# Router logits recomputed from fp16 half pairs: scaled gate blocks, split attention outputs, their schedule slots and a smaller DMA scratch

A Trainium2 kernel in raw Bass, reviewed for correctness before it was run.

## The reference

~~~python
import numpy as np
import jax
import jax.numpy as jnp
def _softmax(x, axis=-1):
    return jax.nn.softmax(x, axis=axis)
def _gelu(x):
    return jax.nn.gelu(x, approximate=True)
def _silu(x):
    return jax.nn.silu(x)
def _sigmoid(x):
    return jax.nn.sigmoid(x)
def _layernorm(x, axis=-1, eps=1e-05):
    m = jnp.mean(x, axis=axis, keepdims=True)
    v = jnp.var(x, axis=axis, keepdims=True)
    return (x - m) / jnp.sqrt(v + eps)
def _scatter_add(tgt, idx, src, axis=0):
    return tgt.at[idx].add(src)
def _segment_sum(src, seg, n):
    return jax.ops.segment_sum(src, seg, n)
kernel_name = 'mk_xattn_ffn_d1_seqx_r4_d0751e'
def setup_inputs(seed: int=0):
    np.random.seed(seed)
    _w = jnp.asarray
    def _rec_inputs():
        import jax
        import jax.numpy as jnp
        _rk = jax.random.key(seed)
        x = -0.000125 + 0.9999 * jax.random.normal(jax.random.fold_in(_rk, 1), (16, 256, 256), jnp.float32)
        _lenS = 256 - jax.random.randint(jax.random.fold_in(_rk, 7), (16,), 0, max(1, 256 // 4) + 1, jnp.int32)
        _lenS2 = 256 - jax.random.randint(jax.random.fold_in(_rk, 8), (16,), 0, max(1, 256 // 4) + 1, jnp.int32)
        _ctx_1024P = jax.random.normal(jax.random.fold_in(_rk, 11), (16, 16, 256), jnp.float32)
        _ctx_1024c = jax.random.dirichlet(jax.random.fold_in(_rk, 511), 0.3 * jnp.ones((16,), jnp.float32), (16, 256))
        _ctx_1024t = jnp.einsum('bsk,bkd->bsd', _ctx_1024c, _ctx_1024P)
        _ctx_1024t = _ctx_1024t * jax.lax.rsqrt(jnp.mean(jnp.square(_ctx_1024t)) + 1e-12) * 0.953939
        ctx_1024 = -1.52775e-05 + 0.999936 * (_ctx_1024t + 0.3 * jax.random.normal(jax.random.fold_in(_rk, 611), (16, 256, 256), jnp.float32))
        return (x, ctx_1024)
    x, ctx_1024 = _rec_inputs()
    def _L0_xattn_setup():
        import jax, jax.numpy as jnp
        import numpy as np
        import math
        NHEADS = 16
        CAUSAL = True
        NEG_INF = -1e+18
        key = jax.random.key(seed)
        kq, kk, kv = jax.random.split(key, 3)
        B, S, D = (4, 2048, 256)
        q = jax.random.normal(kq, (B, S, D), dtype=jnp.float32)
        k = jax.random.normal(kk, (B, S, D), dtype=jnp.float32)
        v = jax.random.normal(kv, (B, S, D), dtype=jnp.float32)
        return {'q': q, 'k': k, 'v': v}
    _L0_xattn_all = _L0_xattn_setup()
    _L0_xattn_in = {k: v for k, v in _L0_xattn_all.items() if k in ()}
    del _L0_xattn_all
    def _L0_ffn_setup():
        import jax, jax.numpy as jnp
        import numpy as np
        B, S, D, H, E = (4, 512, 256, 1024, 8)
        key = jax.random.key(seed)
        ks = jax.random.split(key, 8)
        s_d = 1.0 / np.sqrt(D)
        s_h = 1.0 / np.sqrt(H)
        return {'x': jax.random.normal(ks[0], (B, S, D), dtype=jnp.float32), 'gate_w': jax.random.uniform(ks[1], (E, D), jnp.float32, -s_d, s_d), 'gate_b': jax.random.uniform(ks[2], (E,), jnp.float32, -s_d, s_d), 'w1': jax.random.uniform(ks[3], (E, H, D), jnp.float32, -s_d, s_d), 'b1': jax.random.uniform(ks[4], (E, H), jnp.float32, -s_d, s_d), 'w2': jax.random.uniform(ks[5], (E, D, H), jnp.float32, -s_h, s_h), 'b2': jax.random.uniform(ks[6], (E, D), jnp.float32, -s_h, s_h)}
    _L0_ffn_all = _L0_ffn_setup()
    _L0_ffn_in = {k: v for k, v in _L0_ffn_all.items() if k in ('gate_w', 'gate_b', 'w1', 'b1', 'w2', 'b2')}
    del _L0_ffn_all
    return {'x': x, 'ctx_1024': ctx_1024, 'L0_ffn_gate_w': _L0_ffn_in['gate_w'], 'L0_ffn_gate_b': _L0_ffn_in['gate_b'], 'L0_ffn_w1': _L0_ffn_in['w1'], 'L0_ffn_b1': _L0_ffn_in['b1'], 'L0_ffn_w2': _L0_ffn_in['w2'], 'L0_ffn_b2': _L0_ffn_in['b2']}
def reference(x, ctx_1024, L0_ffn_gate_w, L0_ffn_gate_b, L0_ffn_w1, L0_ffn_b1, L0_ffn_w2, L0_ffn_b2):
    import jax
    import jax.numpy as jnp
    def _L0_xattn_ref(q, k, v):
        import jax, jax.numpy as jnp
        import numpy as np
        import math
        NHEADS = 16
        CAUSAL = True
        NEG_INF = -1e+18
        B, S, D = q.shape
        hd = D // NHEADS
        qh = q.reshape(B, S, NHEADS, hd)
        kh = k.reshape(B, S, NHEADS, hd)
        vh = v.reshape(B, S, NHEADS, hd)
        scores = jnp.einsum('bsqd,bskd->bsqk', qh, kh) / math.sqrt(hd)
        if CAUSAL:
            mask = jnp.tril(jnp.ones((NHEADS, NHEADS), dtype=bool))
            scores = jnp.where(mask, scores, jnp.asarray(NEG_INF, scores.dtype))
        attn = jax.nn.softmax(scores, axis=-1)
        out = jnp.einsum('bsqk,bskd->bsqd', attn, vh)
        return out.reshape(B, S, D)
    def _L0_ffn_ref(x, gate_w, gate_b, w1, b1, w2, b2):
        import jax, jax.numpy as jnp
        import numpy as np
        B, S, D, H, E = (4, 512, 256, 1024, 8)
        b, s, d = x.shape
        xf = x.reshape(-1, d)
        logits = xf @ gate_w.T + gate_b
        top1 = jnp.argmax(logits, axis=-1)
        out = jnp.zeros_like(xf)
        n_experts = w1.shape[0]
        for e in range(n_experts):
            h = jax.nn.relu(xf @ w1[e].T + b1[e])
            y = h @ w2[e].T + b2[e]
            out = out + jnp.where((top1 == e)[:, None], y, jnp.zeros((), y.dtype))
        return out.reshape(b, s, d)
    x = x + _L0_xattn_ref(_layernorm(x, axis=-1), ctx_1024, ctx_1024)
    x = x + _L0_ffn_ref(_layernorm(x, axis=-1), L0_ffn_gate_w, L0_ffn_gate_b, L0_ffn_w1, L0_ffn_b1, L0_ffn_w2, L0_ffn_b2)
    return x
_drawn_inputs = setup_inputs
def setup_inputs(seed=0):
    import zlib
    import numpy as np
    out = dict(_drawn_inputs(seed))
    spreads = {}
    factors = {'L0_ffn_b1': 5.159, 'L0_ffn_b2': 4.053}
    for name, (base, spread) in spreads.items():
        noise = np.random.default_rng([zlib.crc32(name.encode()), seed]).standard_normal(out[name].shape)
        drawn = base * np.exp(spread * noise) if base else spread * noise
        out[name] = jnp.asarray(drawn.astype(out[name].dtype))
    for name, factor in factors.items():
        out[name] = (out[name] * factor).astype(out[name].dtype)
    return out
~~~

## The kernel before

This version passed the check below.

Parts that the change does not touch are left out, as marked.

~~~python
from contextlib import ExitStack
import numpy as np
import concourse.bass as bass
from concourse import mybir
F32 = mybir.dt.float32
F16 = mybir.dt.float16
BF16 = mybir.dt.bfloat16
I32 = mybir.dt.int32
U8 = mybir.dt.uint8
ALU = mybir.AluOpType
ACT = mybir.ActivationFunctionType
AX_X = mybir.AxisListType.X
P = 128
HEADS = 16
EPS = 1e-5
MASKED = -4e18
W_SCALE = 64.0
G = 8
CT = 256
SKIPPED_ROW = 1 << 20
TIMES = {
    "SP": {
# ... lines 23 to 60 left out
            24968, 25005, 25428, 25465, 25903, 25940, 26528, 26565, 27073, 27110, 27601, 27638, 28129, 28166,
            28722, 28759, 29185, 29222, 29849, 29886, 30286, 30323, 30798, 30835, 31442, 31479, 31904, 31941,
            32498, 32535, 32960, 32997, 33553, 33590, 34016, 34053, 34610, 34647, 35072, 35109, 35716, 35753,
            36178, 36215, 36772, 36809, 37234, 37271, 37827, 37864, 38290, 38327, 38884, 38921, 39346, 39383,
            39990, 40027, 40452, 40489, 41045, 41082, 41505, 41542
        ),
        "fill": (26178, 26598, 26787, 27144, 27672, 28200, 28295, 28792),
    },
    "ACT": {
        "weights": (
            984, 1105, 1692, 1753, 1940, 2136, 2452, 2583, 3053, 3252, 3376, 3778, 3840, 4158, 4540, 4849, 5002,
            5438, 5829, 5891, 5952, 6149, 6537, 6856, 7355, 7556, 7811, 7872, 7994, 8235, 9072, 9133, 9373,
            9434, 9839, 10100, 10444, 10581, 10783, 10844, 11569, 11691, 11752, 11813, 12064, 12348, 12409,
            12531, 13959, 14355, 14673, 14735, 17855, 18034, 18616, 19635, 19894, 20256, 20318, 20379, 20545,
            20861, 20944, 21028
        ),
        "keys": (
            1045, 3438, 4282, 5131, 6267, 7295, 8409, 9701, 10723, 11630, 12593, 14177, 14961, 16065, 17010,
            18208
# ... lines 80 to 199 left out
            26463, 26502, 27041, 27080, 27569, 27608, 28097, 28136, 28654, 28694, 29153, 29192, 29781, 29820,
            30238, 30277, 30766, 30805, 31373, 31413, 31872, 31911, 32429, 32469, 32928, 32967, 33485, 33525,
            33984, 34023, 34541, 34581, 35040, 35079, 35647, 35687, 36146, 36185, 36703, 36743, 37202, 37241,
            37759, 37799, 38258, 38297, 38815, 38855, 39314, 39353, 39921, 39961, 40420, 40459, 40977, 41017,
            41476, 41515, 42004, 42043, 42532, 42571, 42824, 42864
        ),
        "counts": (26166,),
    },
    "POOL": {
        "constants": (85, 155, 283),
        "tables": (399,),
        "zeros": (468, 938),
        "statistics": (1439, 2555, 5011, 8584),
        "values": (
            1698, 4164, 5444, 6481, 7531, 8742, 9889, 10990, 12024, 13085, 14183, 15251, 16375, 17606, 18565,
            19378
        ),
        "queries": (
            1946, 2341, 3195, 4287, 5581, 6155, 7301, 8128, 9659, 10587, 11383, 12354, 13965, 14676, 16254,
# ... lines 219 to 337 left out
def xattn_moe_kernel(nc, x, x_t, x_r, k_t, v_t, gate_w, gate_b, w1, b1, w2, b2, out):
    T, D = x.shape
    E = gate_b.shape[1]
    H = w1.shape[2] * P // D
    HD = D // HEADS
    KD, KH = D // P, H // P
    NT = T // P
    NG = NT // G
    NTILES = NT + E - 1
    STRIDE = T + 2 * P
    ROW = D + 4
    HALF = 512
    SCALE = 1.0 / float(np.sqrt(HD))
    WC = 512
    CHUNKS = 2 * E * KD * H // WC
    assert KD * H == KH * D
    NC = T // CT
    CG = NC // NG
    UNITS = CT // 64
    BLK = CT // 8
    CW = BLK * HEADS
    SPARE = E * P
    sorted_rows = nc.dram_tensor("sorted_rows", [E * STRIDE + SPARE, ROW], F32).ap()
    stack = ExitStack()
    with stack:
        def sb(name, shape, dt=F32):
            return stack.enter_context(nc.sbuf_tensor(name, shape, dt))
        def ps(name):
            return stack.enter_context(nc.psum_tensor(name, [P, HALF], F32))
        def sem(name):
            return stack.enter_context(nc.semaphore(name))
        ident = sb("ident", [P, P])
        sel = sb("sel", [P, 8, HD])
        turn_of = sb("turn_of", [P, 8])
        unit_of = sb("unit_of", [P, P // 8])
        mask_q = sb("mask_q", [P, P], BF16)
        mask_k = sb("mask_k", [P, HEADS], BF16)
        before = sb("before", [P, P], BF16)
        ones_bf = sb("ones_bf", [P, P], BF16)
        first_wins = sb("first_wins", [P, E])
        region = sb("region", [P, E])
        gate_bd = sb("gate_bd", [P, HEADS, 8, E])
        owner = sb("owner", [P, 8])
        gate_b_sb = sb("gate_b_sb", [P, E])
        SLOT = 4 * KD * H
        arena = sb("arena", [P, (E + 2) * SLOT], F16)
        HI_1, LO_1, BOTH_2 = [n * KD * H for n in range(3)]
        WIDE, PER_EXPERT = E - 2, 2 * KD * H // WC
        def of_expert(e, n=1):
            return arena[:, e * SLOT:(e + n) * SLOT]
        staged = of_expert(4, 2).bitcast(F32).rearrange("p (g b d) -> p g b d", g=NG, b=G)
# ... lines 389 to 401 left out
        assert BLK * P * 2 == SLOT and HD == HEADS
        SLOT_BLOCKS = BLK // 2
        diagonals = of_expert(E - 1, 3).rearrange("p (b m u a) -> p b m u a", m=8 * HEADS, u=2, a=2)
        q_bd = diagonals[:, 2 * SLOT_BLOCKS:], diagonals[:, 0:SLOT_BLOCKS]
        v_bd = [q_bd[0] if i == NC - 2 else diagonals[:, SLOT_BLOCKS:2 * SLOT_BLOCKS] for i in range(NC)]
        v_flat, q_flat = of_expert(E), of_expert(E + 1)
        rowmax = sb("rowmax", [P, BLK])
        inverse = sb("inverse", [P, BLK])
        o_sb = sb("o_sb", [P, P, HD])
        pay = sb("pay", [P, G, ROW])
        bn6 = sb("bn6", [P, G, 6])
        bn2 = sb("bn2", [P, G, 2])
        gate_sum = sb("gate_sum", [P, E])
        eighths = a_sb[:, 2 * P:3 * P]
        gate_sb = a_sb[:, 3 * P:4 * P]
        route = sb("route", [P, 3, G * E])
        top = sb("top", [P, 2, G])
        onehot = sb("onehot", [P, NG, G, E], BF16)
        seen = sb("seen", [P, NG + 1, E], BF16)
# ... lines 421 to 423 left out
        SHARED, SLOTS = 8, 24
        STAGES = ((0, 9, 1), (9, 8, 2), (17, NTILES - 17, 3))
# ... lines 426 to 445 left out
        FR, XB = 6, 3
# ... lines 447 to 464 left out
        LG, RK, CN = lg_bank[:, 0:G * E], lg_bank[:, G * E:2 * G * E], lg_bank[:, 2 * G * E:2 * G * E + E]
# ... lines 466 to 482 left out
        IDENT, MASK, BEFORE, MINUS_HALF = 2, 6, 8, 9
        TABLES = 2 + 2 * E + SHARED + 2
        SLOT_TABLES = 5
        s_w_hi, s_w_lo = sem("s_w_hi"), sem("s_w_lo")
        s_select = sem("s_select")
        s_xbn, s_xvar, s_xrstd, s_xshift, s_spread, s_stats, s_scaled = [sem(n) for n in
            ("s_xbn", "s_xvar", "s_xrstd", "s_xshift", "s_spread", "s_stats", "s_scaled")]
        s_q, s_q_hi, s_q_lo, s_k_hi, s_k_lo, s_v_hi, s_v_lo = [sem(n) for n in
            ("s_q", "s_q_hi", "s_q_lo", "s_k_hi", "s_k_lo", "s_v_hi", "s_v_lo")]
        s_qk, s_max, s_minus_max, s_exp, s_row_sum, s_inverse, s_a, s_turned, s_a_hi, s_a_lo, s_pv, s_o = [
            sem(n) for n in ("s_qk", "s_max", "s_minus_max", "s_exp", "s_row_sum", "s_inverse", "s_a",
                             "s_turned", "s_a_hi", "s_a_lo", "s_pv", "s_o")]
        s_o_t, s_x1, s_bn, s_var1, s_rstd1, s_ln1, s_logits, s_eighths, s_gate_cols, s_gate_sum, s_gate_bd = [sem(n) for n in
            ("s_o_t", "s_x1", "s_bn", "s_var1", "s_rstd1", "s_ln1", "s_logits", "s_eighths", "s_gate_cols", "s_gate_sum", "s_gate_bd")]
        s_hot, s_seen, s_ranked, s_slot, s_tail = [sem(n) for n in ("s_hot", "s_seen", "s_ranked", "s_slot", "s_tail")]
        s_plan, s_planned, s_packed, s_digit, s_lists, s_count, s_filler = [sem(n) for n in
            ("s_plan", "s_planned", "s_packed", "s_digit", "s_lists", "s_count", "s_filler")]
        PLAN = 19
        s_xn2, s_x2_hi, s_x2_lo = [sem(n) for n in ("s_xn2", "s_x2_hi", "s_x2_lo")]
        s_xt = [sem(f"s_xt{n}") for n in range(XB)]
        s_up, s_h_in, s_h_hi, s_h_lo = [sem(n) for n in ("s_up", "s_h_in", "s_h_hi", "s_h_lo")]
        s_x2, s_down, s_y = [sem(n) for n in ("s_x2", "s_down", "s_y")]
        stage_of = {j: n for n, (first, count, _) in enumerate(STAGES) for j in range(first, first + count)}
        def place_of(j):
            return stage_of[j], j - STAGES[stage_of[j]][0]
        LATER = 3
# ... lines 509 to 545 left out
        PADDED = [1] * (E - 1) + [NTILES - NT]
# ... lines 547 to 560 left out
        def _(eng):
            sp = Line(eng)
            def small_inputs():
                yield
                eng.dma_start(gate_sb, gate_w).then_inc(s_gate, 16)
                eng.dma_start(gate_b_sb[:], bass.AP(tensor=gate_b.tensor, offset=gate_b.offset, ap=[[0, P], [1, E]])
                              ).then_inc(s_gate, 16)
# ... lines 568 to 581 left out
            def load_v():
                for i in range(NC):
                    yield
                    sp.wait_ge(s_v_lo, i)
                    eng.dma_start(v_in[:], vt_v[i]).then_inc(s_vin, 16)
            def load_residual():
                for i in range(NC):
                    yield
                    sp.wait_ge(s_o_t, 4 * (i // CG))
                    sp.wait_ge(s_logits, i // CG)
                    eng.dma_start(o_sb[:, i % CG * BLK:(i % CG + 1) * BLK, :], xr_v[:, i]).then_inc(s_xr[i % CG], 16)
            def load_experts():
                for m in range(WIDE * PER_EXPERT // 2):
                    e, c = m // 4, m % 4
                    yield
                    sp.wait_ge(s_w_hi, 2 * (m - 3))
                    if e == 3:
                        sp.wait_ge(s_xbn, 2 * G + G)
                    if e == 4:
# ... lines 601 to 708 left out
        def _(eng):
# ... lines 710 to 741 left out
            def spread():
                for i in range(NC):
# ... lines 744 to 756 left out
                    for n in range(8 - LATER, 8):
                        if n > 8 - LATER:
                            yield
                        spread_part(eng, i, n)
            def turned_rows():
                for g in range(NG):
                    for n in range(4):
                        yield
                        act.wait_ge(s_o_t, 4 * g + n + 1)
                        act.wait_ge(s_scatter[0], 8 * G * g)
                        act.wait_ge(s_scatter[1], 8 * G * g)
                        eng.copy(pay[:, :, 0:D].rearrange("p b (q d) -> p b q d", d=HD)[:, :, 4 * n:4 * n + 4, :],
                                 tr_bank[:].rearrange("p (q b d) -> p b q d", q=4, b=G)).then_inc(s_x1, 1)
            def exponentials():
                for i in range(NC):
                    yield
                    act.wait_ge(s_minus_max, i + 1)
                    eng.activation(a_sb[:], a_sb[:], ACT.Exp, scale=SCALE).then_inc(s_exp, 1)
                    yield
                    act.wait_ge(s_turned, i + 1)
                    act.wait_ge(s_pv, i)
                    eng.copy(a_hl[:, :, 0, :], at_bank[:].rearrange("p (n q) -> p n q", q=HEADS)).then_inc(s_a_hi, 1)
            def weights():
                for n in range(CHUNKS):
# ... lines 781 to 784 left out
                    if e == E - 1:
                        act.wait_ge(s_qk, NC)
                    eng.activation(hi, src, ACT.Copy, scale=W_SCALE).then_inc(s_w_hi, 1)
            def expert_inputs():
                for j in range(NTILES):
# ... lines 790 to 797 left out
                    if j >= 2:
                        act.wait_ge(s_xt[(j - 2) % XB], 16 * ((j - 2) // XB + 1))
                    eng.copy(x2_hl[:, j % 2, 0:D], xn2).then_inc(s_x2_hi, 1)
            def relus():
                for j in range(NTILES):
                    for c in range(H // HALF):
                        yield
                        act.wait_ge(s_h_in, 2 * j + c + 1)
                        act.wait_ge(s_down, j - 1)
                        act.wait_ge(s_w_lo, CHUNKS if j else 0)
                        eng.activation(h_hi[j % 2][:, c * HALF:(c + 1) * HALF], h_in[:, c], ACT.Relu).then_inc(s_h_hi, 1)
            weave(TIMES["ACT"], spread_first_queries=spread_first_queries(), spread=spread(), queries=queries(),
                  keys=keys(), values=values(), turned_rows=turned_rows(), exponentials=exponentials(),
                  weights=weights(), expert_inputs=expert_inputs(), relus=relus())
        @block.vector
        def _(eng):
            dve = Line(eng)
            def constants():
                yield
                eng.memset(q_flat.bitcast(F32), 0.0).then_inc(s_zero_0, 1)
                yield
                dve.wait_ge(s_const, IDENT)
                eng.tensor_reduce(turn_of[:], ident[:].rearrange("p (u t) -> p t u", t=8), AX_X,
                                  ALU.add).then_inc(s_select, 1)
                eng.tensor_reduce(unit_of[:], ident[:].rearrange("p (u t) -> p u t", t=8), AX_X,
                                  ALU.add).then_inc(s_select, 1)
                dve.wait_ge(s_select, 1)
                eng.tensor_reduce(owner[:], ident[:].rearrange("p (t d) -> p t d", t=8), AX_X, ALU.add).then_inc(s_select, 1)
                eng.tensor_copy(sel[:], turn_of[:].unsqueeze(2).to_broadcast([P, 8, HD])).then_inc(s_select, 1)
                yield
                dve.wait_ge(s_gate_cols, 1)
                eng.tensor_reduce(gate_sum[:], tr_bank[:, 0:P].rearrange("p (h e) -> p e h", e=E), AX_X,
                                  ALU.add).then_inc(s_gate_sum, 1)
                yield
                dve.wait_ge(s_select, 3)
                dve.wait_ge(s_gate, 32)
                eng.tensor_tensor(gate_bd[:], gate_sb.rearrange("p (h e) -> p h e", e=E).unsqueeze(2)
                                  .to_broadcast([P, HEADS, 8, E]), owner[:].unsqueeze(1).unsqueeze(3)
                                  .to_broadcast([P, HEADS, 8, E]), ALU.mult).then_inc(s_gate_bd, 1)
                yield
                eng.memset(seen[:, 0, :], 0.0).then_inc(s_table, 1)
                eng.memset(done[:], 0.0).then_inc(s_table, 1)
                eng.memset(endless[:], 0.0).then_inc(s_table, 1)
                for n in range(E):
                    eng.memset(first_wins[:, n:n + 1], float(E - n)).then_inc(s_table, 1)
                    eng.memset(region[:, n:n + 1], float(n * STRIDE)).then_inc(s_table, 1)
                digit = digit_of[:].rearrange("p (m n) e -> p m n e", n=SHARED)
                for n in range(SHARED):
# ... lines 846 to 849 left out
                eng.tensor_tensor(digit_of[:], digit_of[:], at_expert[:].unsqueeze(1).to_broadcast([1, SLOTS, E]),
                                  ALU.mult).then_inc(s_digit, 1)
            def statistics():
                for g in range(NG):
# ... lines 854 to 864 left out
                    dve.wait_ge(s_xbn, 2 * G * (g + 1))
                    eng.tensor_scalar(xbn2[:, :, 1], xbn2[:, :, 1], EPS, None, ALU.add).then_inc(s_xvar, 1)
                    yield
                    dve.wait_ge(s_xrstd, g + 1)
                    eng.scalar_tensor_tensor(out=xstat[:, g, 1, :], in0=xbn2[:, :, 0], scalar=-1.0,
                                             in1=xstat[:, g, 0, :], op0=ALU.mult, op1=ALU.mult).then_inc(s_xshift, 1)
            def spreads():
                for g in range(NG):
                    yield
                    dve.wait_ge(s_select, 2)
                    dve.wait_ge(s_xshift, g + 1)
                    dve.wait_ge(s_turned, CG * g - 2)
                    for n in range(2):
                        eng.tensor_tensor(spread[:, n], unit_of[:].unsqueeze(2).to_broadcast([P, P // 8, G]),
                                          xstat[:, g, n, :].unsqueeze(1).to_broadcast([P, P // 8, G]),
                                          ALU.mult).then_inc(s_spread, 1)
            def queries():
                for i in range(NC):
# ... lines 883 to 888 left out
                    dve.wait_ge(s_stats, g + 1)
                    eng.tensor_tensor(q, q, scale, ALU.mult).then_inc(s_scaled, 1)
                    yield
                    dve.wait_ge(s_scaled, i + 1)
                    eng.tensor_tensor(q, q, shift, ALU.add).then_inc(s_q, 1)
            def softmax():
                a = a_sb[:].rearrange("p (n k) -> p n k", k=HEADS)
                for i in range(NC):
                    yield
                    dve.wait_ge(s_qk, i + 1)
                    dve.wait_ge(s_minus_max, i)
                    eng.tensor_reduce(rowmax[:], s_ps[i % 2], AX_X, ALU.max).then_inc(s_max, 1)
                    yield
                    dve.wait_ge(s_max, i + 1)
                    dve.wait_ge(s_turned, i)
                    dve.wait_ge(s_gate_bd, 1)
                    dve.wait_ge(s_gate_cols, 1)
                    dve.wait_ge(s_stats, min((i + 2) // CG + 1, NG))
                    eng.tensor_tensor(a, s_ps[i % 2], rowmax[:].unsqueeze(2).to_broadcast([P, BLK, HEADS]),
                                      ALU.subtract).then_inc(s_minus_max, 1)
                    yield
                    dve.wait_ge(s_exp, i + 1)
                    dve.wait_ge(s_a, i)
                    eng.tensor_reduce(inverse[:], a, AX_X, ALU.add).then_inc(s_row_sum, 1)
                    yield
# ... lines 914 to 917 left out
                    eng.tensor_tensor(a_hl[:, :, 1, :], at_bank[:].rearrange("p (n q) -> p n q", q=HEADS),
                                      a_hl[:, :, 0, :], ALU.subtract).then_inc(s_a_lo, 1)
            def outputs():
                for i in range(NC):
                    yield
                    o = o_sb[:, i % CG * BLK:(i % CG + 1) * BLK, :]
                    dve.wait_ge(s_pv, i + 1)
                    dve.wait_ge(s_xr[i % CG], 16 * (i // CG + 1))
                    eng.tensor_tensor(o, pv_ps[i % 2], o, ALU.add).then_inc(s_o, 1)
            def layer_norms():
                for g in range(NG):
                    for b in range(G):
                        yield
                        dve.wait_ge(s_x1, 4 * g + 4)
                        dve.wait_ge(s_ln1, g)
                        eng.bn_stats(bn6[:, b, :], pay[:, b, 0:D]).then_inc(s_bn, 1)
                    for b in range(G):
                        yield
# ... lines 936 to 938 left out
                    dve.wait_ge(s_bn, 2 * G * (g + 1))
                    eng.tensor_scalar(bn2[:, :, 1], bn2[:, :, 1], EPS, None, ALU.add).then_inc(s_var1, 1)
                    yield
                    dve.wait_ge(s_rstd1, g + 1)
                    eng.scalar_tensor_tensor(out=pay[:, :, D], in0=bn2[:, :, 0], scalar=-1.0, in1=pay[:, :, D + 1],
                                             op0=ALU.mult, op1=ALU.mult).then_inc(s_ln1, 1)
            def choose():
                v = [route[:, n, :].rearrange("p (g e) -> p g e", g=G) for n in range(3)]
                lg, rk = [z.rearrange("p (g e) -> p g e", g=G) for z in (LG, RK)]
                best = [top[:, n, :].unsqueeze(2).to_broadcast([P, G, E]) for n in range(2)]
                for g in range(NG):
                    oh = onehot[:, g]
                    yield
                    if g > STAGES[0][2]:
                        dve.wait_ge(s_plan, PLAN * (g - STAGES[0][2]) - 3)
                    dve.wait_ge(s_ln1, g + 1)
                    dve.wait_ge(s_gate_sum, 1)
                    eng.tensor_tensor(v[1], pay[:, :, D:D + 1].to_broadcast([P, G, E]),
                                      gate_sum[:].unsqueeze(1).to_broadcast([P, G, E]), ALU.mult).then_inc(s_hot, 1)
                    yield
                    dve.wait_ge(s_logits, g + 1)
                    eng.tensor_tensor(v[0], lg, pay[:, :, D + 1:D + 2].to_broadcast([P, G, E]), ALU.mult).then_inc(s_hot, 1)
                    yield
                    dve.wait_ge(s_hot, 9 * g + 2)
                    eng.tensor_tensor(v[0], v[0], v[1], ALU.add).then_inc(s_hot, 1)
                    yield
                    dve.wait_ge(s_hot, 9 * g + 3)
                    dve.wait_ge(s_gate, 32)
                    dve.wait_ge(s_table, TABLES)
                    eng.tensor_tensor(v[0], v[0], gate_b_sb[:].unsqueeze(1).to_broadcast([P, G, E]),
                                      ALU.add).then_inc(s_hot, 1)
                    yield
                    dve.wait_ge(s_hot, 9 * g + 4)
                    eng.tensor_reduce(top[:, 0, :], v[0], AX_X, ALU.max).then_inc(s_hot, 1)
                    yield
                    dve.wait_ge(s_hot, 9 * g + 5)
                    eng.tensor_tensor(v[1], v[0], best[0], ALU.is_ge).then_inc(s_hot, 1)
                    yield
                    dve.wait_ge(s_hot, 9 * g + 6)
                    eng.tensor_tensor(v[2], v[1], first_wins[:].unsqueeze(1).to_broadcast([P, G, E]),
                                      ALU.mult).then_inc(s_hot, 1)
                    yield
                    dve.wait_ge(s_hot, 9 * g + 7)
                    eng.tensor_reduce(top[:, 1, :], v[2], AX_X, ALU.max).then_inc(s_hot, 1)
                    yield
                    dve.wait_ge(s_hot, 9 * g + 8)
                    eng.tensor_tensor(oh, v[2], best[1], ALU.is_equal).then_inc(s_hot, 1)
                    yield
                    dve.wait_ge(s_hot, 9 * g + 9)
                    with nc.allow_low_precision("counts up to 32 are exact"):
                        eng.tensor_reduce(seen_now[:], oh.rearrange("p b e -> p e b"), AX_X, ALU.add).then_inc(s_seen, 1)
# ... lines 990 to 1138 left out
        def _(eng):
# ... lines 1140 to 1167 left out
            def statistics():
                for g in range(NG):
                    yield
                    pool.wait_ge(s_const, MINUS_HALF)
                    pool.wait_ge(s_xvar, g + 1)
                    eng.tensor_tensor(xstat[:, g, 0, :], xbn2[:, :, 1], minus_half[:], ALU.pow).then_inc(s_xrstd, 1)
            def queries():
                for i in range(NC):
                    yield
                    pool.wait_ge(s_q_hi, i + 1)
                    q = q_hl[i % 2]
                    eng.tensor_tensor(halves(q, 1), x_in[:, i % 2, :].rearrange("p (b q u) -> p b q u", u=2, q=HEADS),
                                      halves(q, 0), ALU.subtract).then_inc(s_q_lo, 1)
            def keys():
                for i in range(NC):
                    yield
                    pool.wait_ge(s_k_hi, i + 1)
                    eng.tensor_tensor(k_hl[:, :, 1, :], k_in[:].rearrange("p (n k) -> p n k", k=HEADS),
                                      k_hl[:, :, 0, :], ALU.subtract).then_inc(s_k_lo, 1)
            def values():
                for i in range(NC):
                    yield
                    pool.wait_ge(s_v_hi, i + 1)
                    eng.tensor_tensor(halves(v_hl, 1), v_in[:].rearrange("p (b d u) -> p b d u", u=2, d=HD),
                                      halves(v_hl, 0), ALU.subtract).then_inc(s_v_lo, 1)
            def weights_of_softmax():
                a = a_sb[:].rearrange("p (n k) -> p n k", k=HEADS)
                for i in range(NC):
                    yield
                    pool.wait_ge(s_inverse, i + 1)
                    eng.tensor_tensor(a, a, inverse[:].unsqueeze(2).to_broadcast([P, BLK, HEADS]),
                                      ALU.mult).then_inc(s_a, 1)
            def tables():
                yield
                eng.iota(plan[:, 0], pattern=[[1, SLOTS]], base=0, channel_multiplier=0).then_inc(s_lists, 1)
                eng.memset(lower[:], 1.0).then_inc(s_lists, 1)
                pool.wait_ge(s_lists, 2)
                eng.tensor_copy(at_slot[:], plan[:, 0]).then_inc(s_lists, 1)
                eng.tensor_copy(at_expert[:], plan[:, 0, 0:E]).then_inc(s_lists, 1)
                eng.affine_select(out=lower[:], in_=lower[:], compare_op=ALU.is_gt, fill=0.0, base=0,
                                  pattern=[[1, E], [-1, E]], channel_multiplier=0).then_inc(s_lists, 1)
            def layer_norms():
                for g in range(NG):
                    yield
                    pool.wait_ge(s_var1, g + 1)
                    eng.tensor_tensor(pay[:, :, D + 1], bn2[:, :, 1], minus_half[:], ALU.pow).then_inc(s_rstd1, 1)
            def row_tails():
                for g in range(NG):
                    yield
                    pool.wait_ge(s_scatter[0], 8 * G * g)
                    pool.wait_ge(s_scatter[1], 8 * G * g)
                    eng.iota(pay[:].bitcast(I32)[:, :, D + 2], pattern=[[1, G]], base=g * P * G,
                             channel_multiplier=G).then_inc(s_tail, 1)
                    eng.memset(pay[:, :, D + 3], 0.0).then_inc(s_tail, 1)
            def scatters():
                for g in range(NG):
                    for b in range(G):
                        yield
                        pool.wait_ge(s_slot, 4 * g + 4)
                        pool.wait_ge(s_tail, 2 * g + 2)
                        pool.wait_ge(s_ln1, g + 1)
                        pool.wait_ge(s_x1, 4 * g + 4)
                        eng.indirect_dma_start(
                            out=sorted_rows, out_offset=bass.IndirectOffsetOnAxis(ap=slot_i[:, b:b + 1], axis=0),
                            in_=pay[:, b, :], in_offset=None, bounds_check=E * STRIDE - 1,
                            oob_is_err=False).then_inc(s_scatter[b * 2 // G], 16)
            def skipped_rows():
                yield
                pool.wait_ge(s_o_t, 4 * NG)
                pool.wait_ge(s_logits, NG)
                eng.memset(filler, 0.0).then_inc(s_filler, 1)
                pool.wait_ge(s_filler, 1)
                eng.memset(filler.bitcast(I32)[:, :, D + 2], SKIPPED_ROW).then_inc(s_filler, 1)
            def residuals():
                for j in range(NTILES):
                    y = rows[:, j % FR, 0:D]
                    yield
                    pool.wait_ge(s_xn2, j + 1)
                    pool.wait_ge(s_b2[j % 2], 16 * (j // 2 + 1))
                    eng.tensor_tensor(y, y, b2_rows[:, j % 2], ALU.add).then_inc(s_x2, 1)
            def stores():
                for j in range(NTILES):
                    r = j % FR
                    yield
                    pool.wait_ge(s_y, 2 * j + 2)
                    eng.indirect_dma_start(
                        out=out, out_offset=bass.IndirectOffsetOnAxis(
                            ap=rows[:, r, :].bitcast(I32)[:, D + 2:D + 3], axis=0),
                        in_=rows[:, r, 0:D], in_offset=None, bounds_check=T - 1,
                        oob_is_err=False).then_inc(s_out[r], 16)
            weave(TIMES["POOL"], constants=constants(), zeros=zeros(), statistics=statistics(), queries=queries(), keys=keys(),
                  values=values(), weights_of_softmax=weights_of_softmax(), tables=tables(),
                  layer_norms=layer_norms(), row_tails=row_tails(), scatters=scatters(),
                  skipped_rows=skipped_rows(), residuals=residuals(), stores=stores())
        @block.tensor
        def _(eng):
            pe = Line(eng)
            def statistics():
                for g in range(NG):
                    yield
                    pe.wait_ge(s_select, 4)
                    pe.wait_ge(s_spread, 2 * g + 2)
                    pe.wait_ge(s_q, CG * (g - 1))
                    eng.matmul(st_ps[:, g % 2].rearrange("p s u b -> p (s u b)"), sel[:].rearrange("p t d -> p (t d)"),
                               spread[:].rearrange("p s u b -> p (s u b)"), start=True, stop=True).then_inc(s_stats, 1)
# ... lines 1273 to 1288 left out
            def gate_columns():
                yield
                pe.wait_ge(s_gate, 32)
                pe.wait_ge(s_eighths, 1)
                eng.matmul(tr_bank[:, 0:P], eighths, gate_sb, start=True, stop=True).then_inc(s_gate_cols, 1)
            def turned():
                for i in range(NC):
# ... lines 1296 to 1302 left out
            def outputs():
                for i in range(NC):
# ... lines 1305 to 1308 left out
                    pe.wait_ge(s_a_lo, i + 1)
                    pe.wait_ge(s_o, i - 1)
                    for n in range(BLK):
                        for a, v in ((0, 0), (1, 0), (0, 1)):
# ... lines 1313 to 1315 left out
            def turned_outputs():
                for g in range(NG):
                    for n in range(4):
                        yield
                        pe.wait_ge(s_o, CG * (g + 1))
                        pe.wait_ge(s_gate_sum, 1)
                        pe.wait_ge(s_x1, 4 * g + n)
                        for d in range(4):
                            m = eng.transpose(tr_bank[:, d * P:(d + 1) * P], o_sb[:, :, 4 * n + d], ident[:])
                        m.then_inc(s_o_t, 1)
            def gates():
                for g in range(NG):
                    for n in range(4):
                        yield
                        if n == 0:
                            pe.wait_ge(s_gate_bd, 1)
                            pe.wait_ge(s_o, CG * (g + 1))
                            pe.wait_ge(s_slot, 4 * g - 3)
                            if g > STAGES[0][2]:
                                pe.wait_ge(s_plan, PLAN * (g - STAGES[0][2] - 1) + 1)
                        for h in range(4 * n, 4 * n + 4):
                            m = eng.matmul(LG, o_sb[:, :, h], gate_bd[:, h].rearrange("p b e -> p (b e)"), start=h == 0,
                                           stop=h == HEADS - 1)
                    m.then_inc(s_logits, 1)
                    yield
                    pe.wait_ge(s_const, BEFORE)
                    pe.wait_ge(s_hot, 9 * g + 9)
                    pe.wait_ge(s_seen, 2 * g + 2)
                    eng.matmul(RK, before[:], onehot[:, g].rearrange("p b e -> p (b e)"), start=True, stop=False)
                    for b in range(G - 1):
                        eng.matmul(RK[:, (b + 1) * E:], ones_bf[:],
                                   onehot[:, g, b, :].unsqueeze(1).to_broadcast([P, G - 1 - b, E]),
# ... lines 1348 to 1355 left out
            def find_weights(j):
# ... lines 1357 to 1360 left out
                weights_at[j] = nc.snap(shared[n, m] // E ** (slot % SHARED) % E * (2 * SLOT),
                                        min_val=0, max_val=(E - 1) * 2 * SLOT)
            def weights_of(j, at, cols):
                return weight_bytes[:, 2 * at:][:, bass.ds(weights_at[j], 2 * cols)].bitcast(F16)
            def ups():
# ... lines 1366 to 1383 left out
            def downs():
                for j in range(NTILES):
                    y = y_ps[j % 2]
                    for n in range(KH):
                        yield
                        if n == 0:
                            pe.wait_ge(*((s_a_lo, NC), (s_o, NC - 1))[j % 2])
                            pe.wait_ge(s_y, 2 * (j - 1))
                            pe.wait_ge(s_w_lo, CHUNKS)
# ... lines 1393 to 1401 left out
def kernel(x, ctx_1024, L0_ffn_gate_w, L0_ffn_gate_b, L0_ffn_w1, L0_ffn_b1, L0_ffn_w2, L0_ffn_b2):
    import concourse.bacc as bacc
    from concourse.bass_utils import run_bass_kernel_spmd
    B, S, D = x.shape
    E, H, _ = L0_ffn_w1.shape
    T, HD = B * S, D // HEADS
    lay = np.ascontiguousarray
    by_unit, by_q_pair, by_v_pair = (T // 64, 8, 8, HEADS, HD), (T // 64, 8, 4, 2, HEADS, HD), (T // 64, 4, 2, 8, HEADS, HD)
    arrays = {
# ... lines 1411 to 1413 left out
        "k_t": lay(np.transpose(np.reshape(ctx_1024, by_unit), (1, 4, 0, 2, 3))).reshape(P, T * D // P),
        "v_t": lay(np.transpose(np.reshape(ctx_1024, by_v_pair), (3, 4, 0, 1, 5, 2))).reshape(P, T * D // P),
        "gate_w": lay(np.tile(np.transpose(np.reshape(L0_ffn_gate_w, (E, HEADS, HD)), (2, 1, 0)), (8, 1, 1))).reshape(P, HEADS * E),
        "gate_b": lay(np.reshape(L0_ffn_gate_b, (1, E))),
        "w1": lay(np.transpose(np.reshape(L0_ffn_w1, (E, H, D // P, P)), (3, 0, 2, 1))).reshape(P, E, (D // P) * H),
        "b1": lay(np.transpose(np.reshape(L0_ffn_b1, (E, H // P, P)), (0, 2, 1))),
        "w2": lay(np.transpose(np.reshape(L0_ffn_w2, (E, D, H // P, P)), (3, 0, 2, 1))).reshape(P, E, (H // P) * D),
        "b2": lay(L0_ffn_b2),
    }
    nc = bacc.Bacc("TRN2", target_bir_lowering=False, num_devices=1)
    args = [nc.dram_tensor(n, a.shape, mybir.dt.from_np(a.dtype), kind="ExternalInput").ap() for n, a in arrays.items()]
    res = nc.dram_tensor("result", (B * S, D), F32, kind="ExternalOutput").ap()
    xattn_moe_kernel(nc, *args, res)
    got = run_bass_kernel_spmd(nc, [arrays], core_ids=[0])
    return got.results[0]["result"].reshape(B, S, D)
~~~

## The change

The router's logits came from fp32 matmuls over `o_sb` and a block-diagonal `gate_bd`. This version splits both operands into fp16 high and low halves, with the gate scaled by `W_SCALE`, and sums hi·hi, hi·lo and lo·hi in PSUM, undoing the scale when the logits are read. ScalarE writes the high halves of each output chunk into `o_hl`, GpSimd writes the low halves and builds the gate blocks, and the residual loads wait for the splits instead of the logits. The DMA scratch is cut to 2048 to make room for `o_hl`.

~~~diff
--- before.py
+++ after.py
@@ -66,8 +66,9 @@
         ),
         "fill": (26178, 26598, 26787, 27144, 27672, 28200, 28295, 28792),
     },
     "ACT": {
+        "output_halves": (5316, 6999, 7544, 7821, 10139, 11102, 11887, 12396, 14641, 15353, 16633, 16750, 19138, 19643, 20641, 20747),
         "weights": (
             984, 1105, 1692, 1753, 1940, 2136, 2452, 2583, 3053, 3252, 3376, 3778, 3840, 4158, 4540, 4849, 5002,
             5438, 5829, 5891, 5952, 6149, 6537, 6856, 7355, 7556, 7811, 7872, 7994, 8235, 9072, 9133, 9373,
             9434, 9839, 10100, 10444, 10581, 10783, 10844, 11569, 11691, 11752, 11813, 12064, 12348, 12409,
@@ -205,8 +206,10 @@
         ),
         "counts": (26166,),
     },
     "POOL": {
+        "gate_blocks": (2900,),
+        "output_halves": (5386, 7069, 7614, 7891, 10209, 11172, 11957, 12466, 14711, 15423, 16703, 16820, 19208, 19713, 20711, 20817),
         "constants": (85, 155, 283),
         "tables": (399,),
         "zeros": (468, 938),
         "statistics": (1439, 2555, 5011, 8584),
@@ -375,9 +378,10 @@
         before = sb("before", [P, P], BF16)
         ones_bf = sb("ones_bf", [P, P], BF16)
         first_wins = sb("first_wins", [P, E])
         region = sb("region", [P, E])
-        gate_bd = sb("gate_bd", [P, HEADS, 8, E])
+        gate_bd = sb("gate_bd", [P, HEADS, 2, 8, E], F16)
+        gate_hl = sb("gate_hl", [P, 2, HEADS * E], F16)
         owner = sb("owner", [P, 8])
         gate_b_sb = sb("gate_b_sb", [P, E])
         SLOT = 4 * KD * H
         arena = sb("arena", [P, (E + 2) * SLOT], F16)
@@ -407,8 +411,9 @@
         v_flat, q_flat = of_expert(E), of_expert(E + 1)
         rowmax = sb("rowmax", [P, BLK])
         inverse = sb("inverse", [P, BLK])
         o_sb = sb("o_sb", [P, P, HD])
+        o_hl = sb("o_hl", [P, HEADS, P, 2], F16)
         pay = sb("pay", [P, G, ROW])
         bn6 = sb("bn6", [P, G, 6])
         bn2 = sb("bn2", [P, G, 2])
         gate_sum = sb("gate_sum", [P, E])
@@ -493,8 +498,9 @@
             sem(n) for n in ("s_qk", "s_max", "s_minus_max", "s_exp", "s_row_sum", "s_inverse", "s_a",
                              "s_turned", "s_a_hi", "s_a_lo", "s_pv", "s_o")]
         s_o_t, s_x1, s_bn, s_var1, s_rstd1, s_ln1, s_logits, s_eighths, s_gate_cols, s_gate_sum, s_gate_bd = [sem(n) for n in
             ("s_o_t", "s_x1", "s_bn", "s_var1", "s_rstd1", "s_ln1", "s_logits", "s_eighths", "s_gate_cols", "s_gate_sum", "s_gate_bd")]
+        s_gate_hl, s_o_hi, s_o_lo = [sem(n) for n in ("s_gate_hl", "s_o_hi", "s_o_lo")]
         s_hot, s_seen, s_ranked, s_slot, s_tail = [sem(n) for n in ("s_hot", "s_seen", "s_ranked", "s_slot", "s_tail")]
         s_plan, s_planned, s_packed, s_digit, s_lists, s_count, s_filler = [sem(n) for n in
             ("s_plan", "s_planned", "s_packed", "s_digit", "s_lists", "s_count", "s_filler")]
         PLAN = 19
@@ -587,9 +593,10 @@
             def load_residual():
                 for i in range(NC):
                     yield
                     sp.wait_ge(s_o_t, 4 * (i // CG))
-                    sp.wait_ge(s_logits, i // CG)
+                    sp.wait_ge(s_o_hi, i - CG + 1)
+                    sp.wait_ge(s_o_lo, i - CG + 1)
                     eng.dma_start(o_sb[:, i % CG * BLK:(i % CG + 1) * BLK, :], xr_v[:, i]).then_inc(s_xr[i % CG], 16)
             def load_experts():
                 for m in range(WIDE * PER_EXPERT // 2):
                     e, c = m // 4, m % 4
@@ -766,8 +773,15 @@
                         act.wait_ge(s_scatter[0], 8 * G * g)
                         act.wait_ge(s_scatter[1], 8 * G * g)
                         eng.copy(pay[:, :, 0:D].rearrange("p b (q d) -> p b q d", d=HD)[:, :, 4 * n:4 * n + 4, :],
                                  tr_bank[:].rearrange("p (q b d) -> p b q d", q=4, b=G)).then_inc(s_x1, 1)
+            def output_halves():
+                for i in range(NC):
+                    at = slice(i % CG * BLK, (i % CG + 1) * BLK)
+                    yield
+                    act.wait_ge(s_o, i + 1)
+                    act.wait_ge(s_logits, i // CG)
+                    eng.copy(o_hl[:, :, at, 0].rearrange("p h t -> p t h"), o_sb[:, at, :]).then_inc(s_o_hi, 1)
             def exponentials():
                 for i in range(NC):
                     yield
                     act.wait_ge(s_minus_max, i + 1)
@@ -806,9 +820,10 @@
                         act.wait_ge(s_down, j - 1)
                         act.wait_ge(s_w_lo, CHUNKS if j else 0)
                         eng.activation(h_hi[j % 2][:, c * HALF:(c + 1) * HALF], h_in[:, c], ACT.Relu).then_inc(s_h_hi, 1)
             weave(TIMES["ACT"], spread_first_queries=spread_first_queries(), spread=spread(), queries=queries(),
-                  keys=keys(), values=values(), turned_rows=turned_rows(), exponentials=exponentials(),
+                  keys=keys(), values=values(), turned_rows=turned_rows(), output_halves=output_halves(),
+                  exponentials=exponentials(),
                   weights=weights(), expert_inputs=expert_inputs(), relus=relus())
         @block.vector
         def _(eng):
             dve = Line(eng)
@@ -828,13 +843,13 @@
                 dve.wait_ge(s_gate_cols, 1)
                 eng.tensor_reduce(gate_sum[:], tr_bank[:, 0:P].rearrange("p (h e) -> p e h", e=E), AX_X,
                                   ALU.add).then_inc(s_gate_sum, 1)
                 yield
-                dve.wait_ge(s_select, 3)
                 dve.wait_ge(s_gate, 32)
-                eng.tensor_tensor(gate_bd[:], gate_sb.rearrange("p (h e) -> p h e", e=E).unsqueeze(2)
-                                  .to_broadcast([P, HEADS, 8, E]), owner[:].unsqueeze(1).unsqueeze(3)
-                                  .to_broadcast([P, HEADS, 8, E]), ALU.mult).then_inc(s_gate_bd, 1)
+                eng.tensor_scalar(gate_hl[:, 0], gate_sb, W_SCALE, None, ALU.mult).then_inc(s_gate_hl, 1)
+                dve.wait_ge(s_gate_hl, 1)
+                eng.scalar_tensor_tensor(out=gate_hl[:, 1], in0=gate_sb, scalar=W_SCALE, in1=gate_hl[:, 0], op0=ALU.mult,
+                                         op1=ALU.subtract).then_inc(s_gate_hl, 1)
                 yield
                 eng.memset(seen[:, 0, :], 0.0).then_inc(s_table, 1)
                 eng.memset(done[:], 0.0).then_inc(s_table, 1)
                 eng.memset(endless[:], 0.0).then_inc(s_table, 1)
@@ -900,9 +915,9 @@
                     eng.tensor_reduce(rowmax[:], s_ps[i % 2], AX_X, ALU.max).then_inc(s_max, 1)
                     yield
                     dve.wait_ge(s_max, i + 1)
                     dve.wait_ge(s_turned, i)
-                    dve.wait_ge(s_gate_bd, 1)
+                    dve.wait_ge(s_gate_hl, 2)
                     dve.wait_ge(s_gate_cols, 1)
                     dve.wait_ge(s_stats, min((i + 2) // CG + 1, NG))
                     eng.tensor_tensor(a, s_ps[i % 2], rowmax[:].unsqueeze(2).to_broadcast([P, BLK, HEADS]),
                                       ALU.subtract).then_inc(s_minus_max, 1)
@@ -956,9 +971,11 @@
                     eng.tensor_tensor(v[1], pay[:, :, D:D + 1].to_broadcast([P, G, E]),
                                       gate_sum[:].unsqueeze(1).to_broadcast([P, G, E]), ALU.mult).then_inc(s_hot, 1)
                     yield
                     dve.wait_ge(s_logits, g + 1)
-                    eng.tensor_tensor(v[0], lg, pay[:, :, D + 1:D + 2].to_broadcast([P, G, E]), ALU.mult).then_inc(s_hot, 1)
+                    eng.scalar_tensor_tensor(out=v[0], in0=lg, scalar=1.0 / W_SCALE,
+                                             in1=pay[:, :, D + 1:D + 2].to_broadcast([P, G, E]), op0=ALU.mult,
+                                             op1=ALU.mult).then_inc(s_hot, 1)
                     yield
                     dve.wait_ge(s_hot, 9 * g + 2)
                     eng.tensor_tensor(v[0], v[0], v[1], ALU.add).then_inc(s_hot, 1)
                     yield
@@ -1196,8 +1213,23 @@
                     yield
                     pool.wait_ge(s_inverse, i + 1)
                     eng.tensor_tensor(a, a, inverse[:].unsqueeze(2).to_broadcast([P, BLK, HEADS]),
                                       ALU.mult).then_inc(s_a, 1)
+            def gate_blocks():
+                yield
+                pool.wait_ge(s_select, 3)
+                pool.wait_ge(s_gate_hl, 2)
+                for n in range(2):
+                    eng.tensor_tensor(gate_bd[:, :, n], gate_hl[:, n].rearrange("p (h e) -> p h e", e=E).unsqueeze(2)
+                                      .to_broadcast([P, HEADS, 8, E]), owner[:].unsqueeze(1).unsqueeze(3)
+                                      .to_broadcast([P, HEADS, 8, E]), ALU.mult).then_inc(s_gate_bd, 1)
+            def output_halves():
+                for i in range(NC):
+                    at = slice(i % CG * BLK, (i % CG + 1) * BLK)
+                    hi, lo = [o_hl[:, :, at, n].rearrange("p h t -> p t h") for n in range(2)]
+                    yield
+                    pool.wait_ge(s_o_hi, i + 1)
+                    eng.tensor_tensor(lo, o_sb[:, at, :], hi, ALU.subtract).then_inc(s_o_lo, 1)
             def tables():
                 yield
                 eng.iota(plan[:, 0], pattern=[[1, SLOTS]], base=0, channel_multiplier=0).then_inc(s_lists, 1)
                 eng.memset(lower[:], 1.0).then_inc(s_lists, 1)
@@ -1256,8 +1288,9 @@
                         in_=rows[:, r, 0:D], in_offset=None, bounds_check=T - 1,
                         oob_is_err=False).then_inc(s_out[r], 16)
             weave(TIMES["POOL"], constants=constants(), zeros=zeros(), statistics=statistics(), queries=queries(), keys=keys(),
                   values=values(), weights_of_softmax=weights_of_softmax(), tables=tables(),
+                  gate_blocks=gate_blocks(), output_halves=output_halves(),
                   layer_norms=layer_norms(), row_tails=row_tails(), scatters=scatters(),
                   skipped_rows=skipped_rows(), residuals=residuals(), stores=stores())
         @block.tensor
         def _(eng):
@@ -1327,16 +1360,18 @@
                 for g in range(NG):
                     for n in range(4):
                         yield
                         if n == 0:
-                            pe.wait_ge(s_gate_bd, 1)
-                            pe.wait_ge(s_o, CG * (g + 1))
+                            pe.wait_ge(s_gate_bd, 2)
+                            pe.wait_ge(s_o_hi, CG * (g + 1))
+                            pe.wait_ge(s_o_lo, CG * (g + 1))
                             pe.wait_ge(s_slot, 4 * g - 3)
                             if g > STAGES[0][2]:
                                 pe.wait_ge(s_plan, PLAN * (g - STAGES[0][2] - 1) + 1)
                         for h in range(4 * n, 4 * n + 4):
-                            m = eng.matmul(LG, o_sb[:, :, h], gate_bd[:, h].rearrange("p b e -> p (b e)"), start=h == 0,
-                                           stop=h == HEADS - 1)
+                            for a, w in ((0, 0), (0, 1), (1, 0)):
+                                m = eng.matmul(LG, o_hl[:, h, :, a], gate_bd[:, h, w].rearrange("p b e -> p (b e)"),
+                                               start=(h, a, w) == (0, 0, 0), stop=(h, a) == (HEADS - 1, 1))
                     m.then_inc(s_logits, 1)
                     yield
                     pe.wait_ge(s_const, BEFORE)
                     pe.wait_ge(s_hot, 9 * g + 9)
@@ -1419,9 +1454,9 @@
         "b1": lay(np.transpose(np.reshape(L0_ffn_b1, (E, H // P, P)), (0, 2, 1))),
         "w2": lay(np.transpose(np.reshape(L0_ffn_w2, (E, D, H // P, P)), (3, 0, 2, 1))).reshape(P, E, (H // P) * D),
         "b2": lay(L0_ffn_b2),
     }
-    nc = bacc.Bacc("TRN2", target_bir_lowering=False, num_devices=1)
+    nc = bacc.Bacc("TRN2", target_bir_lowering=False, num_devices=1, dynamic_dma_scratch_size=2048)
     args = [nc.dram_tensor(n, a.shape, mybir.dt.from_np(a.dtype), kind="ExternalInput").ap() for n, a in arrays.items()]
     res = nc.dram_tensor("result", (B * S, D), F32, kind="ExternalOutput").ap()
     xattn_moe_kernel(nc, *args, res)
     got = run_bass_kernel_spmd(nc, [arrays], core_ids=[0])
~~~

## The check

The check is the build for the chip, then a run in the instruction-level simulator with its race detector on. The run must end, and the outputs must be finite and agree with the reference within bounds. The ways it can end:

A. it passes
B. a data race: two accesses to the same memory (SBUF, PSUM or DRAM) that nothing orders, a PSUM bank conflict among them
C. a semaphore race: a wait that different increments can meet, or an increment or clear that is not ordered with a wait and can change what the wait sees
D. deadlock or hang: instructions wait on each other for ever, whether the build finds the cycle, the simulator stops, or the run times out
E. NaN or inf turns up in an output or on the way
F. wrong values: finite, but they differ from the reference by more than the check allows
G. a read of memory that was never written or still holds another tile's data, or an access out of bounds
H. the build refuses the kernel: no space, an operand or instruction that the hardware rules do not allow, or a check of the builder such as low-precision accumulation
I. the chip stops the program with an error

## The review, before the run

The numbers are NC=16, NG=4, CG=4, BLK=32, E=8, HEADS=16.

**`o_sb` reuse.** Chunk i of the residual overwrites chunk i-4. Its readers are now the transposes, the ScalarE copy and the GpSimd subtract. `load_residual` waits for `s_o_t` at `4 * (i // CG)` and for `s_o_hi` and `s_o_lo` at `i - CG + 1`, which is exactly chunk i-4's increment. The gate matmuls no longer read `o_sb`, so dropping `s_logits` there is sound. `skipped_rows` still waits for `s_logits` at NG. PE reached that only after `s_o_hi` and `s_o_lo` at 16, so the new readers are covered if `filler` lies over `o_sb`.

**`o_hl`.** ScalarE writes after `s_o >= i + 1` and `s_logits >= i // CG`, so group g's writes follow the gate matmuls of group g-1. GpSimd waits for `s_o_hi >= i + 1` and inherits both orders. PE waits for both counters at `CG * (g + 1)`, that is 4, 8, 12 and 16, so all four chunks and both halves are written. Adjacent chunks touch different words, and the halves of one word are ordered.

**Gate operands.** `gate_sb` lies in `a_sb`, which the first softmax subtract overwrites. That subtract now waits for `s_gate_hl` at 2, after both DVE reads, and still for `s_gate_cols`. The low half waits for `s_gate_hl` at 1 before it reads the high half. GpSimd waits for `s_select` at 3, and the third DVE increment is `owner`. `s_gate_bd` gets two increments and PE waits for 2.

**PSUM.** Start is set only at (0,0,0) and stop only at (15,1,0), with 48 matmuls between. The Trainium skill's PSUM page says a start clears the written bits of the whole bank, so RK in the same bank matters. RK follows LG in the same generator, and the `s_slot` and `s_plan` guards remain. In the DVE read only `lg` is in PSUM.

**Shapes and types.** `o_hl[:, h, :, a]` is [128,128] with step 2, and `gate_bd[:, h, w]` flattens to 64 contiguous columns, so the output is [128,64]. Both matmul operands are fp16. The rearranged copy is [P,32,16] on both sides. The GpSimd block build keeps the three free dimensions of the old DVE instruction.

**Numerics.** The scaled gate stays within 4. The omitted lo·lo terms and the rounding of the low halves leave a logit error near 1e-7. The closest top-two gap among 4096 tokens should be around 1e-4. `1.0 / W_SCALE` is exact and is applied once. The shift term still uses the unscaled `gate_sum`.

**Space.** `o_hl` takes 16·128·2·2 = 8192 bytes per partition and `gate_hl` takes 512. `gate_bd` stays at 4096. If the default scratch is the 16 KiB carveout on the Trainium skill's SBUF page, the cut frees 14336 bytes, more than the 8704 added. At 16 bytes per descriptor, 2048 bytes give about 128 entries if each engine's ring has one partition line. A 128-row indirect DMA needs about 9 per engine. A builder rule on this size remains possible.

**Schedule order.** This place deserves the least trust, because some of the weave times are not shown. Both `output_halves` lists have 16 entries for 16 yields, and `gate_blocks` has one for one. GpSimd entries come 70 after ScalarE's. The old residual wait already forced the gates of group g before `outputs` of chunk 4(g+1), so ScalarE's wait for `s_logits` agrees with the old order. One possible cycle is a `turned_rows` step placed before the group's last `output_halves` while PE places the gates before that transpose. `turned_rows` needs that same last output and then a transpose, so it should come later. `gate_blocks` at 2900 waits only for early DVE constants. DVE must already have done those before the first softmax subtract.

Chances: A 78%, B 5%, C 1%, D 7%, E 1%, F 3%, G 1%, H 4%, I 0%.

Forecast: A.

## The result

The version passed the check. It also gave the right result on a Trainium2 chip.

## Which parts matter

Each of these was run through the same check:

- the change without its part at lines 832 to 904 (from `dve.wait_ge(s_select, 3)`) of the kernel before: was refused by the build ("AssertionError: tensor_tensor free size mismatch: AP[0] has 2048 elements per partition, AP[1] has 1024 elements per partition /   line 827, in xattn_moe_kernel: @block.vector /   line 1151, in _: weave(TIMES["DVE"], constants=constants(), statistics=statistics(), spreads=spreads(),")
- the change without its part at lines 960 to 1260 (from `eng.tensor_tensor(v[0], lg, pay[:, :, D + 1:D + 2].to_broadcast([P, G,`) of the kernel before: deadlocked ("DeadlockException: Deadlock detected! / simulate(): machine quiescent with 19 timeline(s) still parked — deadlock: /   core 0 I-197: parked on SemWait { wait: SyncWait { sync_type: semaphore, id: 162, ant_name: Some("s_k_lo"), wait_mode: sem_ge_imm, wait_value: Some(7), wait_reg: None }, receive_overhead_ns: 0 }")
- the change without its part at lines 1331 to 1423 (from `pe.wait_ge(s_gate_bd, 1)`) of the kernel before: was refused by the build ("AssertionError: ran out of SBUF while allocating tensor pay (dt.float32[128, 8, 260]); need 8320B, have 4672B (base=224672, top=229344) /   line 1459, in kernel: xattn_moe_kernel(nc, *args, res) /   line 416, in xattn_moe_kernel: pay = sb("pay", [P, G, ROW])")

## Why

The version holds because both new operands have counted writers and each reused buffer has a wait that matches its last reader. The DMA scratch was also cut so that the new buffers fit. The full version passed the check with the race detector on.

**Space.** `o_hl` adds 8192 bytes per partition and `gate_hl` adds 512. `gate_bd` stays at 4096, because twice the elements at half the width cancel.

The run without the last part lost both the new gate matmuls and `dynamic_dma_scratch_size=2048`. It stopped at "need 8320B, have 4672B", which is 3648 bytes short at `pay`. Of the two, the scratch size is the one that changes how much SBUF is left at that point, so some cut is needed. If the default is the 16 KiB named on the Trainium skill's SBUF page, the cut frees 14336 bytes. The earlier kernel fitted, so the shortfall is at most the 8704 bytes added.

**Writers of the new operands.** PE waits with `pe.wait_ge(s_gate_bd, 2)`, and GpSimd's `gate_blocks` increments twice. PE also waits for `s_o_hi` and `s_o_lo` at `CG * (g + 1)`, which is 4, 8, 12 and 16 against sixteen increments of each.

The run without the GpSimd generators deadlocked. In that run nothing increments `s_gate_bd` or `s_o_lo`. PE's first gate step, and the residual load of trip i=4 (which waits for `s_o_lo` at 1), therefore wait for increments that exist nowhere in that run's code. This is a missing producer rather than a cycle. The message shows one of 19 parked timelines, waiting for `s_k_lo` at 7, and does not name its engine.

The run without the DVE part was refused for "2048 elements per partition" against 1024. The old builder cannot fill the new `gate_bd`.

**Reuse of `o_sb`.** The residual load of chunk i overwrites chunk i-4. `sp.wait_ge(s_o_hi, i - CG + 1)` and its `s_o_lo` twin count exactly chunk i-4's increment, and `s_o_t` covers the transposes. With `i - CG` the wait would miss that chunk, and GpSimd could still be reading it unless a schedule order not printed here prevented that. That slip was not run.

**Reuse of `o_hl`.** `act.wait_ge(s_logits, i // CG)` puts group g's high halves after group g-1's matmuls. GpSimd follows through `s_o_hi`. Without that wait ScalarE could overwrite halves PE still reads, unless a schedule order not printed here prevented that (not run).

**`gate_sb` inside `a_sb`.** The softmax subtract overwrites it. It now waits for `s_gate_hl` at 2, after both DVE readers, and still for `s_gate_cols`, after the PE reader.

**Accumulation flags.** The start test became `(h, a, w) == (0, 0, 0)`, true once in 48 matmuls. Had `start=h == 0` stayed, all three products of head 0 would start. The Trainium skill's PSUM page says each start clears the bits and overwrites, so only the last product of head 0 would remain (not run).

**Numerics.** Multiplying by 64 is exact, and the gate's magnitude stays within 4. Multiplying by `owner`, which is 0 or 1, is also exact. `scalar=1.0 / W_SCALE` undoes the scale once, before the unscaled `gate_sum` shift and the bias. Leaving it out would make the matmul term 64 times too large against those terms. The run that lacked this line also lacked the GpSimd work and deadlocked first, so its effect on values was not run.

**Not settled.** No run removed a single wait, the ScalarE copy or the SP waits alone. The weave order rests on the pass itself, since some of the times it uses are not printed. The margin of the 2048-byte scratch is unknown.

## On a chip

Nothing shown says that the simulator checks whether 2048 bytes of scratch can hold the descriptors of the GpSimd scatters and stores; the Trainium skill's page on debugging hangs lists too many descriptors for the carveout on the Pool queue as a cause of hangs. The reported run on a Trainium2 chip gave the right result, which answers this for these shapes only and does not show the margin.

## The review in hindsight

The forecast was right. The steps that decided it were the counts: "exactly chunk i-4's increment" for `o_sb`, two increments against a wait of 2 for `s_gate_bd`, and start set once over 48 matmuls.

The space item also held up. It worked out that 8704 bytes were added, and the build without the cut ran out of room at `pay`, which confirms that a smaller scratch is a necessary part of the change, though not that it must be 2048.

Two supporting figures were weaker than the rest. "The closest top-two gap among 4096 tokens should be around 1e-4" was an estimate with no data behind it; the split's small error follows from the number formats, though it was not measured either. The estimate of "about 128 entries" for the scratch assumed a ring layout that nothing shown confirms, and the review rightly left a chance for a refusal there.

The schedule was named as the place of least trust. That was fair: the review argued from dependences because part of the order could not be read.

## What to carry to other kernels

When an operand is split into halves made by other engines, recount every wait on it: the consumer's waits must cover the writers of all halves, directly or through other engines' waits, and the next writer of the source must be ordered after the new readers in the same way. When one accumulated product becomes several in a group that opens with a start, check that the start flag is set on the first matmul of the group and on no later one, because each start clears the bank's written bits in the quadrants it writes. Add up the bytes per partition of new buffers, and find what pays for them: here the build without the scratch cut was refused for lack of SBUF.
